# A change to a kernel

A Trainium2 kernel in raw Bass. Each change is traced through the code before it is run; then its result is given, and at the end why.

## The inputs

The reference program's inputs, by name, type and shape:

~~~text
x: float32 [64, 64, 256]
ctx_2048: float32 [64, 64, 256]
itok_BxS_0_1023: int32 [64, 64]
mask_BxS2_bk0: bool [64, 64]
L0_ffn_gate_w: float32 [32, 256]
L0_ffn_gate_bias: float32 [32]
L0_ffn_w1: float32 [32, 256, 128]
L0_ffn_w2: float32 [32, 128, 256]
L0_ffn_w3: float32 [32, 256, 128]
L0_ffn_shared_gate: float32 [256, 256]
L0_ffn_shared_up: float32 [256, 256]
L0_ffn_shared_down: float32 [256, 256]
L1_xattn_Wh: float32 [2, 128, 128]
L1_xattn_wg_w: float32 [256, 256]
L1_xattn_wo_w: float32 [256, 256]
L1_xattn_gn_gamma: float32 [256]
L1_xattn_gn_beta: float32 [256]
L1_ffn_in_gamma: float32 [256]
L1_ffn_in_beta: float32 [256]
L1_ffn_agg_w: float32 [256, 256]
L1_ffn_agg_b: float32 [256]
L1_ffn_pn_gamma: float32 [256]
L1_ffn_pn_beta: float32 [256]
L1_ffn_d1_w: float32 [256, 1024]
L1_ffn_d1_b: float32 [1024]
L1_ffn_d2_w: float32 [1024, 256]
L1_ffn_d2_b: float32 [256]
L1_ffn_bc_w: float32 [256, 256]
L1_ffn_bc_b: float32 [256]
L1_ffn_gate_w: float32 [256, 256]
L1_ffn_gate_b: float32 [256]
L1_ffn_out_gamma: float32 [256]
L1_ffn_out_beta: float32 [256]
L2_xattn_W_kvc: float32 [256, 64]
L2_xattn_W_dq: float32 [256, 96]
L2_xattn_W_uq: float32 [96, 2048]
L2_xattn_W_qr: float32 [96, 1024]
L2_xattn_W_uk: float32 [64, 2048]
L2_xattn_W_kr: float32 [64, 64]
L2_xattn_W_uv: float32 [64, 2048]
L2_xattn_W_o: float32 [2048, 256]
L2_ffn_w1: float32 [704, 256]
L2_ffn_w2: float32 [704, 256]
L2_ffn_w3: float32 [256, 704]
L3_xattn_gamma: float32 []
L3_ffn_gate_w: float32 [8, 256]
L3_ffn_w1: float32 [8, 256, 176]
L3_ffn_w2: float32 [8, 176, 256]
L3_ffn_w3: float32 [8, 256, 176]
L3_ffn_sw1: float32 [256, 176]
L3_ffn_sw2: float32 [176, 256]
L3_ffn_sw3: float32 [256, 176]
~~~

## The kernel

This version passes the check below. Parts that the changes do not touch are left out, as marked.

~~~python
from contextlib import ExitStack
import numpy as np
import concourse.bass as bass
from concourse import mybir
ALU = mybir.AluOpType
ACT = mybir.ActivationFunctionType
AX = mybir.AxisListType
F32 = mybir.dt.float32
BF16 = mybir.dt.bfloat16
I32 = mybir.dt.int32
U32 = mybir.dt.uint32
U8 = mybir.dt.uint8
F32R = mybir.dt.float32r
P = 128
B, S, D = 64, 64, 256
N = B * S
NT = N // P
# ... lines 18 to 26 left out
H2, HD2, KVC, QC, R2, LOOKBACK = 16, 128, 64, 96, 64, 8
# ... lines 28 to 38 left out
LANES = 2
CREDIT = LANES
WIDE = 4
def ready(t, lanes=LANES):
    return t + 1 + lanes
def freed(t):
    return t + 1
# ... lines 46 to 51 left out
def settle(eng, passed):
    eng.sem_inc(passed, 1)
# ... lines 54 to 67 left out
def constants():
    c = np.zeros((P, CONST_W), np.float32)
    def put(name, v, rows=slice(0, P)):
        a, b = CONSTS[name]
        c[rows, a:b] = v
    put("ident", np.eye(P, dtype=np.float32))
    half = R2 // 2
# ... lines 75 to 82 stand in the diff
    gam = (1.0 - 2.0 ** (-5.0 - np.arange(H1, dtype=np.float32))).astype(np.float32)
    expo = np.arange(S, dtype=np.float32)[None, :] - np.arange(S, dtype=np.float32)[:, None]
    dm = np.where(expo[None] <= 0, gam[:, None, None] ** expo[None], 0.0).astype(np.float32)
    dm = dm / np.sqrt(dm.sum(-1))[:, None, :] / np.sqrt(np.float32(HD1))
    put("decay", dm.transpose(1, 0, 2).reshape(S, H1 * S), slice(0, S))
    put("one", 1.0)
    put("diag", (i[None, :] // 8 == i[:, None] // 8).astype(np.float32))
    put("blank", (N + 8 * (i[:, None] % 8) + np.arange(8)[None, :]).astype(np.float32))
# ... lines 91 to 98 left out
def open_sems(nc, ctx, names):
    OPENED.append(names)
    got = {n: nc.alloc_semaphore(f"{n}_{len(OPENED)}") for n in names.split()}
    HELD.extend(got.values())
    return got
# ... lines 104 to 107 left out
def give_credit(pool, sems, names, step=1):
    for n in names.split():
        pool.sem_inc(sems[n], CREDIT * step)
# ... lines 111 to 119 left out
def newton_rstd(nc, c, link, src, mean, rstd, cols, eps):
# ... lines 121 to 124 left out
    row = lambda n: c.small[:, n, cols]
# ... lines 126 to 150 left out
        last = nc.tensor.transpose(bank[:, k * P:(k + 1) * P], src[:, k * P:(k + 1) * P], c.ident)
# ... lines 152 to 154 left out
        self.space, self.at = space, 0
# ... lines 156 to 159 left out
def stage_l0_attention(nc, c):
    with ExitStack() as ctx:
        sb = lambda n, sh, dt=F32: ctx.enter_context(nc.sbuf_tensor(n, sh, dt))
        CTX, LEAD, KR, R, CH = 10, 3, 6, 3, 4
# ... lines 164 to 171 left out
        rot = sb("rot_a", [P, R, 2, P])
# ... lines 173 to 265 left out
        def _(pe):
            def features(t):
                pe.wait_ge(s["xn_ready"], t + 1)
                wait(pe, "feat_copied", t)
                transpose_tile(nc, c, feat, xn[:, t % R, :]).then_inc(s["feat_ready"], 1)
# ... lines 271 to 289 left out
            def scores(t):
                pe.wait_ge(s["feat_copied"], t + 1)
                wait(pe, "x_done", t - 2)
                for b in range(2):
                    q = slice(64 * b, 64 * b + 64)
                    for k in range(DK):
                        last = nc.tensor.matmul(att(t)[q, 0:S], xT[:, t % R, k, q], ctxT[:, t % CTX, k, q],
                                                start=(k == 0), stop=(k == DK - 1))
                last.then_inc(s["scores_ready"], 1)
# ... lines 299 to 317 left out
        def _(act):
# ... lines 319 to 322 left out
            def feat_copy(t):
                act.wait_ge(s["feat_ready"], t + 1)
                wait(act, "scores_ready", t + 1 - R)
                act.copy(xT[:, t % R, :, :].rearrange("p k n -> p (k n)"), feat).then_inc(s["feat_copied"], 1)
            def key_copy(t):
                act.wait_ge(s["keys_ready"], t + 1)
                act.copy(c.kvc[:, t, :], keys(t)[:, P:P + KVC])
                act.copy(c.keysT[0:64, t * P:(t + 1) * P], keys(t)[0:64, 0:P]).then_inc(s["key_copied"], 1)
# ... lines 331 to 335 left out
            def exponent(t):
                act.wait_ge(s["soft_ready"], t + 1)
                wait(act, "probT_ready", t + 1 - R)
# ... lines 339 to 344 left out
            act.copy(gram[:, :, :].rearrange("p h n -> p (h n)"), c.bank[7][:, 0:D]).then_inc(s["a_gram"], 1)
            act.wait_ge(s["a_weights"], 80)
            act.copy(wk[:, :, KVC:P], c.bank[6][:, 0:DK * R2].rearrange("p (k n) -> p k n", k=DK)).then_inc(s["a_wk"], 1)
# ... lines 348 to 350 left out
        def _(dve):
# ... lines 352 to 358 left out
            def norm(t):
# ... lines 360 to 362 left out
                if t == PER:
                    for n in range(1, CH):
                        chunk_stats(n)
                    newton_rstd(nc, c, ch.link, c.bn, c.mean, c.rstd, slice(PER, NT), LN_EPS)
                wait(dve, "feat_ready", t + 1 - R)
                normalize(nc, c, xn[:, t % R, :], t).then_inc(s["xn_ready"], 1)
            def rotate(t):
                if t == 0:
                    dve.wait_ge(s["consts_loaded"], 16)
                dve.wait_ge(s["key_copied"], t + 1)
                wait(dve, "keys_done", t + 1 - R)
# ... lines 374 to 381 stand in the diff
                    ch.link(v.tensor_copy(drop[:, :, :], mask8[:, :, :]))
                    ch.link(v.tensor_reduce(any_valid[:, :], drop[:, :, :], AX.X, ALU.max))
                    ch.link(v.tensor_scalar(drop[:, :, :], drop[:, :, :], 1.0, -NEG, ALU.subtract, ALU.mult))
                dve.wait_ge(s["scores_ready"], t + 1)
                wait(dve, "prob_ready", t + 1 - R)
                ch.link(v.scalar_tensor_tensor(out=sc[:, t % R, :], in0=att(t)[:, 0:S], scalar=D ** -0.5,
                                               in1=drop[:, t, :], op0=ALU.mult, op1=ALU.add))
                v.tensor_reduce(nmax[:, t:t + 1], sc[:, t % R, :], AX.X, ALU.max, negate=True).then_inc(s["soft_ready"], 1)
            sch = Chain(dve, s["stat_chain"])
            def add(t):
# ... lines 392 to 396 left out
                dve.wait_ge(s["read_ready"], t + 1)
                v.scalar_tensor_tensor(out=c.x[:, t, :], in0=att(t)[:, 0:D], scalar=rec[:, t:t + 1], in1=c.x[:, t, :],
                                       op0=ALU.mult, op1=ALU.add).then_inc(s["x_done"], 1)
                dve.wait_ge(s["x_done"], t + 1)
# ... lines 401 to 412 left out
def stage_l0_ffn(nc, c):
    with ExitStack() as ctx:
        sb = lambda n, sh, dt=F32: ctx.enter_context(nc.sbuf_tensor(n, sh, dt))
        NE, LATE, R, GROUP, HALF = NT * E0, NT // 2, 3, 4, NT // 2 * E0
# ... lines 417 to 424 left out
        left = tb_tc[:, 0:NT * (E0 + 4)].rearrange("p (t e) -> p t e", t=NT)
# ... lines 426 to 431 left out
        place, digit = spare[:, 0:HALF], spare[:, HALF:2 * HALF]
# ... lines 433 to 476 left out
        def _(pe):
            def features(t):
                pe.wait_ge(s["xn_ready"], t + 1)
                wait(pe, "feat_copied", t - 1)
                transpose_tile(nc, c, feat(t), xn[:, t % R, :]).then_inc(s["feat_ready"], 1)
# ... lines 482 to 503 left out
            def clear(bank, n, stop):
                return nc.tensor.matmul(bank[:, 0:n], zeros_b[:, 0:P], zeros_b[:, 0:n], start=not stop, stop=stop,
                                        skip_group_check=True)
            def add_counts(t):
                mine = chosen_b[:, t * E0:(t + 1) * E0]
                at = t % LATE
# ... lines 510 to 558 left out
        def _(act):
# ... lines 560 to 565 left out
            def scores(t):
                if t % GROUP == GROUP - 1:
                    g = t // GROUP
                    act.wait_ge(s["logit_ready"], t + 1)
                    nc.scalar.activation(score[:, g * GROUP:(g + 1) * GROUP, :].rearrange("p t e -> p (t e)"),
                                         c.bank[4 + g % 2][:, 0:GROUP * E0], ACT.Sigmoid).then_inc(s["score_ready"], 1)
# ... lines 572 to 598 left out
        def _(dve):
# ... lines 600 to 617 left out
                v.tensor_tensor(c.x[:, t, :], down(t), c.x[:, t, :], ALU.add).then_inc(s["x_done"], 1)
# ... lines 619 to 704 left out
            def number_slots():
# ... lines 706 to 709 left out
                row, tile = (found[:, :, :].rearrange("p (h v) b -> p h v b", v=2)[:, :, n, :] for n in range(2))
# ... lines 711 to 753 left out
        sb = lambda n, sh, dt=F32: ctx.enter_context(nc.sbuf_tensor(n, sh, dt))
# ... lines 755 to 808 left out
            def features(g):
                pe.wait_ge(s[gathered[g % XG]], 16 * (g // XG) + 16)
                wait(pe, "xT_ready", g - 1)
                transpose_tile(nc, c, feat(g), xg[:, g % XG, 0:D]).then_inc(s["feat_ready"], 1)
# ... lines 813 to 826 left out
                nc.tensor.transpose(turned(g), hid[:, g % 2, :], c.ident).then_inc(s["turned_ready"], 1)
# ... lines 828 to 847 left out
            def features(g):
                act.wait_ge(s["feat_ready"], g + 1)
                wait(act, "hidden_ready", g + 1 - XT)
                act.copy(xT[:, g % XT, :], feat(g)).then_inc(s["xT_ready"], 1)
# ... lines 852 to 855 left out
            def copy(g):
                act.wait_ge(s["turned_ready"], g + 1)
                wait(act, "down_ready", g - 1)
                act.copy(hT[:, g % 2, :], turned(g)).then_inc(s["hT_ready"], 1)
# ... lines 860 to 893 left out
        sb = lambda n, sh, dt=F32: ctx.enter_context(nc.sbuf_tensor(n, sh, dt))
# ... lines 895 to 972 left out
                    transpose_tile(nc, c, feat(j), xn[:, j, :]).then_inc(s["feat_ready"], 1)
# ... lines 974 to 1076 left out
def stage_l1_mix(nc, c):
    with ExitStack() as ctx:
        sb = lambda n, sh, dt=F32: ctx.enter_context(nc.sbuf_tensor(n, sh, dt))
# ... lines 1080 to 1087 left out
        pair = lambda p: (2 * p, 2 * p + 1)
# ... lines 1089 to 1172 left out
        def _(dve):
            ch, sch = Chain(dve, s["mix_chain"]), Chain(dve, s["stat_chain"])
            v = nc.vector
            def stats(p):
                dve.wait_ge(s["mixed_ready"], p + 1)
                for a, t in enumerate(pair(p)):
                    last = v.bn_stats(bn[:, t, :], mixed(p)[:, a * D:(a + 1) * D])
                ch.link(last)
                for t in pair(p):
                    last = v.bn_aggr(mv[:, t, :], bn[:, t, :])
                ch.link(last)
                v.tensor_scalar(ve[:, cols(p)], mv[:, cols(p), 1], GN_EPS, None, ALU.add).then_inc(s["var_ready"], 1)
# ... lines 1185 to 1191 left out
                v.tensor_tensor(both, out(p)[:, :], both, ALU.add).then_inc(s["x_done"], 1)
# ... lines 1193 to 1206 left out
def stage_l1_think(nc, c):
    with ExitStack() as ctx:
        sb = lambda n, sh, dt=F32: ctx.enter_context(nc.sbuf_tensor(n, sh, dt))
        M = B
# ... lines 1211 to 1214 left out
        row = {n: first.take(M, 1, D)[:, 0, :] for n in ("in_gamma", "in_beta", "agg_b", "pn_gamma", "pn_beta", "d2_b", "bc_b")}
# ... lines 1216 to 1219 left out
        wqr = then.take(QC, H2, R2); wo = then.take(P, H2, D)
        scale = float(np.float32(1.0) / np.sqrt(np.float32(HD2 + R2)))
# ... lines 1222 to 1241 left out
        both = lambda p: c.bank[SUMS[p % 4]][:, :]
# ... lines 1243 to 1330 left out
        def _(pe):
            def features(t):
                pe.wait_ge(s["xn_ready"], t + 1)
                wait(pe, "feat_copied", t - 1)
                transpose_tile(nc, c, feat(t), xn[:, t, :]).then_inc(s["feat_ready"], 1)
# ... lines 1336 to 1384 left out
            def add_pair(p):
                if p == 0:
                    pe.wait_ge(s["biased_ready"], NT)
                    pe.wait_ge(s["t_added"], 2 + STEPS1)
                    pe.wait_ge(s["feat_copied"], NT)
# ... lines 1390 to 1399 left out
            for h in range(H2):
                r = slice(64 * (h % 2), 64 * (h % 2) + 64)
                hp = h // 2
# ... lines 1403 to 1409 left out
        def _(act):
            def copies(w):
                for t in share(w):
                    act.wait_ge(s["feat_ready"], t + 1)
                    wait(act, "pre_ready", t + 1 - XT)
                    act.copy(xT[:, t % XT, :], feat(t)).then_inc(s["feat_copied"], 1)
            copies(0)
            for n in range(2 + STEPS1):
                copies(n + 1)
                act.wait_ge(s["t_turned"], n + 1)
                act.copy(nT[:, :], c.bank[0][:, 0:DK * M]).then_inc(s["t_turn_copied"], 1)
# ... lines 1421 to 1432 left out
            for g in range(GR):
                act.wait_ge(s["shift_ready"], g + 1)
                for t in group(g):
# ... lines 1436 to 1446 stand in the diff
        def _(dve):
            ch = Chain(dve, s["t_chain"])
            gch = Chain(dve, s["g_chain"])
# ... lines 1450 to 1476 left out
            def features(w):
                for t in share(w):
                    normalize(nc, c, xn[:, t, :], t).then_inc(s["xn_ready"], 1)
# ... lines 1480 to 1487 left out
            dve.sem_inc(s["stats_done"], 1)
# ... lines 1489 to 1514 left out
            v.tensor_tensor(n1[:, :], c.bank[1][0:M, 0:D], row["bc_b"][:, :], ALU.add).then_inc(s["t_added"], 1)
# ... lines 1516 to 1531 left out
            def back(g):
                t = group(g)[-1]
                dve.wait_ge(s["norm_ready"], t + 1)
                gch.link(v.tensor_tensor(gate[:, t, :], gate[:, t, :], wide["out_gamma"][:, :], ALU.mult))
                for t in group(g):
                    if t % WIDE < WIDE - 1:
                        dve.wait_ge(s["gain_ready"], (WIDE - 1) * g + t % WIDE + 1)
                    if g == 0:
                        dve.wait_ge(s["lifted"], NT)
                    last = v.tensor_tensor(c.x[:, t, :], c.x[:, t, :], gate[:, t, :], ALU.add)
                gch.link(last)
                for t in group(g):
                    last = v.bn_stats(c.bn[:, t, :], c.x[:, t, :])
                if g == GR - 2:
                    sch.link(last)
            for g in range(GR + 1):
# ... lines 1548 to 1551 left out
                if g >= 1:
                    back(g - 1)
                if g < GR:
                    middle(g)
def stage_l2_attention(nc, c):
    with ExitStack() as ctx:
        sb = lambda n, sh, dt=F32: ctx.enter_context(nc.sbuf_tensor(n, sh, dt))
# ... lines 1559 to 1578 stand in the diff
            return slice(4 * m, 4 * m + 4)
        def side(n):
            return slice(64 * n, 64 * n + 64)
        def place(h):
            return 4 * (h % 2) + 2 * (h // 2 % 2) + h % 8 // 4
        feat = lambda j: bank(j, 3)[:, 0:D]
        down = lambda j: bank(j, 3)[0:QC, D:D + P]
        @block.gpsimd
        def _(pool):
# ... lines 1588 to 1601 stand in the diff
                                            mx[:, j, heads(n)].unsqueeze(2).broadcast_to([P, HP, S]),
                                            ALU.subtract).then_inc(s["shifted_ready"], 1)
                for n in range(2):
                    pool.wait_ge(s["sum_ready"], halves(t, n))
                    nc.gpsimd.tensor_tensor(sc[:, j, heads(n), :], sc[:, j, heads(n), :],
# ... lines 1607 to 1626 stand in the diff
        @block.tensor
        def _(pe):
            def features(t, j):
                pe.wait_ge(s["xn_ready"], ready(t))
                transpose_tile(nc, c, feat(j), xn[:, j, :]).then_inc(s["feat_ready"], 1)
            def compress(t, j):
                pe.wait_ge(s["feat_copied"], ready(t))
                for k in range(DK):
                    last = nc.tensor.matmul(down(j), wdq[:, k, :], xT[:, j, k * P:(k + 1) * P],
                                            start=(k == 0), stop=(k == DK - 1))
                last.then_inc(s["qc_ready"], 1)
# ... lines 1638 to 1644 stand in the diff
            def turn(t, j, n):
                pe.wait_ge(s["prob_ready"], halves(t, n))
                for m in range(4):
                    hp = 4 * n + m
                    last = nc.tensor.transpose(bank(j, 2 + n)[:, m * P:(m + 1) * P],
                                               sc[:, j, 2 * hp:2 * hp + 2, :].rearrange("p h n -> p (h n)"), c.ident)
                last.then_inc(s["turned_ready"], 1)
            def read(t, j):
                pe.wait_ge(s["kv_ready"], ready(t))
                for n in range(2):
                    pe.wait_ge(s["turned_copied"], halves(t, n))
                    settle(pe, s["read_passed"])
                    for b in range(2):
                        for col in range(2):
                            for row in range(2):
                                m = 4 * n + 2 * col
                                out = bank(j, row)[side(col), n * D:(n + 1) * D].rearrange("p (i k q) -> p i k q", i=2, k=2)
                                last = nc.tensor.matmul(out[:, :, b, :], kv2[side(row), j, b, side(col)],
                                                        scT[side(row), j, m:m + 2, side(b)], start=True, stop=True)
                                if (n, b, col) == (1, 1, 1):
                                    last.then_inc(s["read_ready"], 1)
            def project(t, j):
                for row in range(2):
                    pe.wait_ge(s["read_copied"], halves(t, row))
                    for hp in (2 * row, 2 * row + 1, 4 + 2 * row, 5 + 2 * row):
# ... lines 1670 to 1687 stand in the diff
                if left > 2:
                    features(t + 2, j)
                turn(t, j, 0)
                if left > 2:
                    compress(t + 2, j)
# ... lines 1693 to 1707 stand in the diff
            step(NT - 2, 0, 2)
            step(NT - 1, 1, 1)
        @block.scalar
        def _(act):
            def norm(t):
                if t >= NT:
                    return
                act.wait_ge(s["feat_ready"], freed(t))
                nc.scalar.activation(xn[:, t % 2, :], c.x[:, t, :], ACT.Identity, bias=c.shift[:, t:t + 1],
                                     scale=c.rstd[:, t:t + 1]).then_inc(s["xn_ready"], 1)
            def features(t):
                if t >= NT:
                    return
                act.wait_ge(s["feat_ready"], ready(t))
                act.wait_ge(s["qc_ready"], freed(t))
                act.copy(xT[:, t % 2, :], feat(t % 2)).then_inc(s["feat_copied"], 1)
            def compress(t):
                if t >= NT:
                    return
                act.wait_ge(s["qc_ready"], ready(t))
                act.wait_ge(s["q_ready"], freed(t))
                act.copy(qcT[:, t % 2, :], down(t % 2)).then_inc(s["qc_copied"], 1)
            def exponent(t, j):
                for n in range(2):
                    act.wait_ge(s["shifted_ready"], halves(t, n))
                    nc.scalar.activation(sc[:, j, heads(n), :], sc[:, j, heads(n), :], ACT.Exp).then_inc(s["exp_ready"], 1)
            def turned(t, j, n):
                act.wait_ge(s["read_ready"], halves(t - LANES, 1))
                act.wait_ge(s["turned_ready"], halves(t, n))
                act.copy(scT[:, j, four(n), :].rearrange("p h n -> p (h n)"),
                         bank(j, 2 + n)[:, :]).then_inc(s["turned_copied"], 1)
            def read(t, j):
                act.wait_ge(s["out_ready"], freed(t))
                act.wait_ge(s["read_ready"], halves(t, 1))
                for row in range(2):
# ... lines 1743 to 1755 stand in the diff
                    return
                act.wait_ge(s["read_ready"], halves(t - LANES, 1))
                for b in range(2):
                    for row in range(2):
                        last = act.copy(kv2[side(row), j, b, :].rearrange("p (c n) -> p c n", c=2),
                                        at_tile(c.kvc, t)[side(b), :].unsqueeze(1).broadcast_to([64, 2, 64]))
# ... lines 1762 to 1784 stand in the diff
        def _(dve):
            v = nc.vector
# ... lines 1787 to 1799 stand in the diff
                dve.wait_ge(s["turned_ready"], halves(t - LANES, n))
                ch.link(v.scalar_tensor_tensor(out=sc[:, j, heads(n), :], scalar=NEG, op0=ALU.mult, op1=ALU.add,
                                               in0=at_tile(c.drop, t).unsqueeze(1).broadcast_to([P, HP, S]),
                                               in1=bank(j, n)[:, :].rearrange("p (h n) -> p h n", h=HP)))
                v.tensor_reduce(mx[:, j, heads(n)], sc[:, j, heads(n), :], AX.X, ALU.max).then_inc(s["max_ready"], 1)
            def sums(t, j, n):
                ch = Chain(dve, s["summed"], 2 * t + n)
                dve.wait_ge(s["exp_ready"], halves(t, n))
                ch.link(v.tensor_reduce(sm[:, j, heads(n)], sc[:, j, heads(n), :], AX.X, ALU.add))
                v.reciprocal(sm[:, j, heads(n)], sm[:, j, heads(n)]).then_inc(s["sum_ready"], 1)
            def back(t, j):
                dve.wait_ge(s["out_ready"], ready(t))
                v.tensor_tensor(at_tile(c.x, t), bank(j, 2)[:, 0:D], at_tile(c.x, t), ALU.add).then_inc(s["x_done"], 1)
            def stats(t):
                dve.wait_ge(s["x_done"], ready(t))
                v.bn_stats(at_tile(c.bn, t), at_tile(c.x, t))
            def step(t, j):
                for n in range(2):
                    maxima(t, j, n)
                stats(t - 1)
                for n in range(2):
                    sums(t, j, n)
                rope(t + 1, 1 - j)
                back(t, j)
            def softened(t, j):
                for n in range(2):
                    maxima(t, j, n)
                for n in range(2):
                    sums(t, j, n)
            sch = Chain(dve, s["stat_chain"])
            finish_stats(nc, c, sch, LATE4, c.shift)
            dve.sem_inc(s["stats_done"], 1)
            rope(0, 0)
            softened(0, 0)
            rope(1, 1)
            back(0, 0)
            with dve.Fori(0, NT // 2 - 1) as i:
                step(2 * i + 1, 1)
                step(2 * i + 2, 0)
            softened(NT - 1, 1)
            dve.wait_ge(s["sum_ready"], halves(NT - 1, 1))
            finish_stats(nc, c, sch, EARLY)
            back(NT - 1, 1)
            stats(NT - 2)
            stats(NT - 1)
def stage_l2_ternary(nc, c):
    with ExitStack() as ctx:
        sb = lambda n, sh, dt=F32: ctx.enter_context(nc.sbuf_tensor(n, sh, dt))
        IN, GROUPS, LAST = 4, NT // 4, FT2 - 1
        W, TAIL = IN * P, HID2 - (FT2 - 1) * P
# ... lines 1850 to 1853 left out
        s = open_sems(nc, ctx, "stat_chain p_xq p_high p_low p_keys p_values p_ones p_stored0 p_stored1 p_loaded m_loaded pad_set wgate_ready wup_ready wtail_ready "
# ... lines 1855 to 1869 left out
        def _(sp):
            sp.dma_start(c.gam3[:, :], c.d["gamma3"].broadcast_to([P, 1])).then_inc(s["m_loaded"], 16)
# ... lines 1872 to 1882 left out
            for n in range(BUF3):
# ... lines 1884 to 1889 left out
                for b, base in enumerate(BASE3):
                    q_rows = batch_rows(c.q_parts, n, b).unsqueeze(1)
                    sp.dma_start(whole(c.q3[base:base + ROWS3, n, :]),
                                 q_rows.broadcast_to([2 * DQ3, 2, H3 * D])).then_inc(s["p_loaded"], 16)
# ... lines 1894 to 1898 left out
        def _(pool):
# ... lines 1900 to 1911 left out
            def fixed_rows(t):
                for n, (a, value) in enumerate(((c.k3, 1.0), (c.q3, 0.0))):
                    for m, base in enumerate(BASE3):
                        at = slice(base + ROWS3, base + 2 * ROWS3)
# ... lines 1916 to 1918 left out
            def hidden_low(g, f):
# ... lines 1920 to 1922 left out
                at = rows(f)
# ... lines 1924 to 1927 left out
            def prepare(t):
# ... lines 1929 to 1933 left out
                elif t == 2 * BUF3 + 4:
# ... lines 1935 to 1937 left out
                    for i in range(4):
                        sums = DQ3 * (i ^ 1)
# ... lines 1940 to 1950 left out
        def _(pe):
            def features(g):
                pe.wait_ge(s["xn_ready"], IN * (g + 1))
                if g:
                    pe.wait_ge(s["xlow_ready"], DK * g)
                for k in range(DK):
                    for i in range(IN):
                        last = nc.tensor.transpose(feat(k)[:, i * P:(i + 1) * P], xn[:, i, k * P:(k + 1) * P], c.ident)
                    last.then_inc(s["feat_ready"], 1)
# ... lines 1960 to 1965 left out
            def upward(g, f):
# ... lines 1967 to 1975 left out
                for n, (dst, done, w_ready) in enumerate(((gate(f), "gate_ready", "wgate_ready"), (up(f), "up_ready", "wup_ready"))):
                    if (g, f) == (0, 0):
                        pe.wait_ge(s[w_ready], 1)
                    at = f * P
# ... lines 1980 to 2007 left out
        def _(act):
# ... lines 2009 to 2019 left out
            def hidden_high(g, f):
# ... lines 2021 to 2023 left out
                at = rows(f)
# ... lines 2025 to 2050 left out
        def _(dve):
# ... lines 2052 to 2062 left out
            def hidden(g, f):
# ... lines 2064 to 2068 left out
                at = rows(f)
# ... lines 2070 to 2118 left out
def stage_l3_attention(nc, c):
    with ExitStack() as ctx:
        sb = lambda n, sh, dt=F32: ctx.enter_context(nc.sbuf_tensor(n, sh, dt))
        R = ROWS3
        BUF, LEAD, QU = BUF3, 2, 4
# ... lines 2124 to 2141 left out
        scores = lambda r: c.bank[r % NP1]
# ... lines 2143 to 2158 left out
        def place(t, i, r):
            return BASE3[r % 2], t % BUF, (QU * (r // 2) + i) * D
# ... lines 2161 to 2183 left out
        def _(sp):
# ... lines 2185 to 2205 left out
            def lay_rows(a):
                sp.wait_ge(s["rows_ready"], tile_ready(a.t))
                settle(sp, s["sp_passed"])
                for b, base in enumerate(BASE3):
                    at = slice(base + TOP_ROW3, base + TOP_ROW3 + 2)
# ... lines 2211 to 2301 left out
                pool.wait_ge(s["x_done"], tile_ready(a.t) - 1)
# ... lines 2303 to 2307 left out
                nc.gpsimd.tensor_tensor(at_tile(c.x, a.t), at_tile(c.x, a.t), on[:, 0, :], ALU.add).then_inc(s["x_done"], 1)
# ... lines 2309 to 2434 left out
            def maxima(a, i, r):
                if i == 0 and r == 0:
                    dve.wait_ge(s["max_turned"], tile_ready(a.t) - BUF)
                    dve.wait_ge(s["max_split"], tile_ready(a.t) - BUF)
                dve.wait_ge(s["scores_ready"], unit_ready(a.t, i, r))
                at = 2 * (QU * (r // 2) + i)
                v.tensor_reduce(mx[:, a.n, r % 2, 0, at:at + 2], scores(r)[:, :].rearrange("p (a n) -> p a n", a=2), AX.X,
                                ALU.max, negate=True).then_inc(s["max_ready"], 1)
# ... lines 2443 to 2451 left out
            def stats(a):
                dve.wait_ge(s["x_done"], tile_ready(a.t))
                v.bn_stats(at_tile(c.bn, a.t), at_tile(c.x, a.t))
# ... lines 2455 to 2481 left out
def stage_l3_moe(nc, c):
    with ExitStack() as ctx:
        sb = lambda n, sh, dt=F32: ctx.enter_context(nc.sbuf_tensor(n, sh, dt))
# ... lines 2485 to 2523 left out
        scores = c.bank[3][:, 0:WIDE * E3]
        counts = c.bank[3][:, 64:64 + (WIDE + 1) * E3].rearrange("p (a e) -> p a e", e=E3)
        slot = lambda t: t % (RING * WIDE)
        tiles = lambda i: range(WIDE * i, WIDE * i + WIDE)
# ... lines 2528 to 2613 left out
        def _(pe):
# ... lines 2615 to 2649 left out
                    pe.wait_ge(s["feat_copied"], tile(u) + 1)
# ... lines 2651 to 2665 left out
            def features(n):
                pe.wait_ge(s[got_in[n % GOT]], 16 * (n // GOT) + 16)
                wait(pe, "xT_ready", n - 1)
                transpose_tile(nc, c, feat(n), got[:, n % GOT, 0:D]).then_inc(s["feat_ready"], 1)
# ... lines 2670 to 2715 left out
        def _(act):
# ... lines 2717 to 2728 left out
            def copy(u):
                act.wait_ge(s["turned_ready"], u + 1)
                wait(act, "down_ready", u - 1)
                act.copy(hT[:, u % 2, :], turned(u)).then_inc(s["hT_ready"], 1)
            def features(n):
                act.wait_ge(s["feat_ready"], n + 1)
                wait(act, "hidden_ready", FIRST + n - 2)
                act.copy(xT[:, n % 3, :], feat(n)).then_inc(s["xT_ready"], 1)
# ... lines 2737 to 2759 left out
        def _(dve):
# ... lines 2761 to 2784 left out
            def place(i):
# ... lines 2786 to 2805 left out
            def tables():
# ... lines 2807 to 2812 left out
                at, step = 0, 1
                while step < E3:
                    v.tensor_copy(ends[:, 1 - at, 0:step], ends[:, at, 0:step])
                    ch.link(v.tensor_tensor(ends[:, 1 - at, step:E3], ends[:, at, step:E3], ends[:, at, 0:E3 - step], ALU.add))
                    at, step = 1 - at, 2 * step
# ... lines 2818 to 2923 left out
def first_layers(nc, c):
    with ExitStack() as keys:
        c.keysT = keys.enter_context(nc.sbuf_tensor("keysT", [P, N], F32))
# ... lines 2927 to 2967 left out
        sb = lambda n, sh, dt=F32: ctx.enter_context(nc.sbuf_tensor(n, sh, dt))
        c.bank = [ctx.enter_context(nc.psum_tensor(f"bank{k}", [P, 512], F32)) for k in range(8)]
# ... lines 2970 to 2977 left out
        c.ident, c.cos, c.sin, c.before, c.iota = (part(n) for n in ("ident", "cos", "sin", "before", "iota"))
# ... lines 2979 to 2991 left out
def lay_out(inputs):
# ... lines 2993 to 3014 left out
    for n in ("in_gamma", "in_beta", "agg_b", "pn_gamma", "pn_beta", "d1_b", "d2_b", "bc_b", "gate_b",
              "out_gamma", "out_beta"):
        a["f1_" + n] = f["L1_ffn_" + n].reshape(1, -1)
    a["f1_d1_b"] = f["L1_ffn_d1_b"].reshape(HID1 // P, P).T
    for n in ("agg_w", "d1_w", "d2_w", "bc_w", "gate_w"):
        a["f1_" + n] = f["L1_ffn_" + n]
    a.update({
        "wdq": f["L2_xattn_W_dq"],
# ... lines 3023 to 3029 stand in the diff
        "g3w": f["L3_ffn_gate_w"].T,
        "e3w1": f["L3_ffn_w1"], "e3w2": f["L3_ffn_w2"], "e3w3": f["L3_ffn_w3"],
        "s3w1": f["L3_ffn_sw1"], "s3w2": f["L3_ffn_sw2"], "s3w3": f["L3_ffn_sw3"],
    })
    return {k: np.ascontiguousarray(v) for k, v in a.items()}
# ... lines 3035 to 3045 left out
~~~

## The check

Each version is built for the chip and then run in the instruction-level simulator with its race detector on. The run must end, and the outputs must be finite and agree with the reference within bounds. A version can fail by a data race, a semaphore race, a deadlock, NaN or inf, wrong values, a read of memory that it has not written, or a refusal by the build. The simulator fills memory that was never written with NaN and refuses most reads of bytes that still belong to an earlier tile.

## Change 1, to the kernel above

~~~diff
--- before.py
+++ after.py
@@ -75,8 +75,8 @@
     inv_freq = (np.float32(1.0) / np.float32(10000.0) ** (np.arange(half, dtype=np.float32) / np.float32(half))).astype(np.float32)
     ang = (np.arange(S, dtype=np.float32)[:, None] * inv_freq).astype(np.float32)
     cos, sin = (np.tile(f(ang).T.astype(np.float32), (1, 2)) for f in (np.cos, np.sin))
-    put("cos", np.concatenate([cos, cos]), slice(64, 128))
-    put("sin", np.concatenate([sin, -sin]), slice(64, 128))
+    put("cos", np.concatenate([cos] * 4))
+    put("sin", np.concatenate([sin] * 4))
     i = np.arange(P)
     put("before", (i[:, None] < i[None, :]).astype(np.float32))
     put("iota", np.arange(64, dtype=np.float32)[None, :])
@@ -374,8 +374,8 @@
                 kr = keys(t)[:, 0:P]
                 v.tensor_tensor(rot[64:P, t % R, 0, :], kr[64:P, :], c.cos[64:P, :], ALU.mult)
                 v.tensor_tensor(rot[96:P, t % R, 1, :], kr[64:96, :], c.sin[64:96, :], ALU.mult)
-                v.tensor_tensor(rot[64:96, t % R, 1, :], kr[96:P, :], c.sin[96:P, :],
-                                ALU.mult).then_inc(s["rot_ready"], 1)
+                v.scalar_tensor_tensor(out=rot[64:96, t % R, 1, :], in0=kr[96:P, :], scalar=-1.0, in1=c.sin[96:P, :],
+                                       op0=ALU.mult, op1=ALU.mult).then_inc(s["rot_ready"], 1)
             def soften(t):
                 if t == 0:
                     dve.wait_ge(s["a_masks"], 32)
@@ -1436,11 +1436,10 @@
                     nc.scalar.activation(gate[:, t, :], summed(t), ACT.Identity, bias=shift[:, t:t + 1],
                                          scale=rs_g[:, t:t + 1]).then_inc(s["norm_ready"], 1)
             act.wait_ge(s["l_weights"], 144)
-            act.mul(c.wq[:, :, KVC:P], wqr, scale)
+            act.mul(c.wq[:, H2 // 2:H2, :].rearrange("p h n -> p (h n)"), wqr.rearrange("p h n -> p (h n)"), scale)
             act.wait_ge(s["l_pre"], 1)
             for n in range(2):
-                act.mul(c.wq[:, 8 * n:8 * n + 8, 0:KVC],
-                        c.bank[6 + n][0:QC, :].rearrange("p (h n) -> p h n", h=8), scale)
+                act.mul(c.wq[:, 4 * n:4 * n + 4, :].rearrange("p h n -> p (h n)"), c.bank[6 + n][0:QC, :], scale)
             for n in range(4):
                 act.copy(c.wvo[:, 2 * n:2 * n + 2, :].rearrange("p h n -> p (h n)"), c.bank[2 + n][:, :])
         @block.vector
@@ -1559,20 +1558,18 @@
         HP = H2 // 2
         wdq, wq, wvo = c.wdq, c.wq, c.wvo
         xn = sb("xn_l", [P, LANES, D]); xT = sb("xT_l", [P, LANES, D]); qcT = sb("qcT", [QC, LANES, P])
-        q = sb("q_l", [P, LANES, H2, P]); rot = sb("rot_l", [P, LANES, H2, P])
-        key = sb("key_l", [P, LANES, P]); kv2 = sb("kv2", [P, LANES, 2, P])
+        q = sb("q_l", [P, LANES, HP, P]); qa = sb("qa_l", [P, LANES, HP, P]); rot = sb("rot_l", [P, LANES, HP, P])
+        key = sb("key_l", [P, LANES, P]); key_r = sb("key_r_l", [P, LANES, 2, 2, S]); kv2 = sb("kv2", [P, LANES, 2, P])
         sc = sb("sc_l", [P, LANES, H2, S]); scT = sb("scT_l", [P, LANES, HP, P])
         mx = sb("mx_l", [P, LANES, H2]); sm = sb("sm_l", [P, LANES, H2])
         rd = sb("rd_l", [P, LANES, HP, P])
-        s = open_sems(nc, ctx, "stat_chain stats_done read_passed xn_ready feat_ready feat_copied qc_ready qc_copied q_ready "
+        s = open_sems(nc, ctx, "stat_chain stats_done read_passed abs_passed key_zero xn_ready feat_ready feat_copied qc_ready qc_copied q_ready "
                       "nope_copied rope_done rope_added kv_ready key_ready scores_ready max_ready shifted_ready exp_ready sum_ready prob_ready turned_ready "
                       "turned_copied read_ready read_copied out_ready x_done masked summed")
         def bank(j, n): return c.bank[4 * j + n]
         block = ctx.enter_context(nc.Block())
         def halves(t, n):
             return 2 * t + n + 1 + 2 * CREDIT
-        def quarters(t, m):
-            return 4 * t + m + 1 + 4 * CREDIT
         def heads(n):
             return slice(n * HP, n * HP + HP)
         def four(m):
@@ -1588,14 +1585,10 @@
             give_credit(pool, s, "xn_ready feat_ready feat_copied qc_ready qc_copied q_ready nope_copied "
                         "kv_ready key_ready out_ready x_done")
             give_credit(pool, s, "scores_ready max_ready shifted_ready exp_ready sum_ready prob_ready "
-                        "turned_ready turned_copied read_ready read_copied", 2)
-            give_credit(pool, s, "rope_done rope_added", 4)
-            def key_copy(t, j):
-                pool.wait_ge(s["rope_added"], quarters(t - 1, 3))
-                pool.wait_ge(s["scores_ready"], halves(t - LANES, 1))
-                nc.gpsimd.tensor_copy(key[:, j, :], c.keysT[:, bass.ds(t * P, P)]).then_inc(s["key_ready"], 1)
+                        "turned_ready turned_copied read_ready read_copied rope_done rope_added", 2)
+            nc.gpsimd.memset(key_r[:, :, :, :, :], 0.0).then_inc(s["key_zero"], 1)
             def softmax(t, j):
-                pool.wait_ge(s["rope_added"], quarters(t, 3))
+                pool.wait_ge(s["rope_added"], halves(t, 1))
                 for n in range(2):
                     pool.wait_ge(s["max_ready"], halves(t, n))
                     nc.gpsimd.tensor_tensor(sc[:, j, heads(n), :], sc[:, j, heads(n), :],
@@ -1607,20 +1600,16 @@
                                             sm[:, j, heads(n)].unsqueeze(2).broadcast_to([P, HP, S]),
                                             ALU.mult).then_inc(s["prob_ready"], 1)
             def rope_add(t, j):
-                pool.wait_ge(s["key_ready"], ready(t))
                 pool.wait_ge(s["prob_ready"], halves(t - 1, 1))
-                for m in range(4):
-                    pool.wait_ge(s["rope_done"], quarters(t, m))
-                    nc.gpsimd.tensor_tensor(q[64:P, j, four(m), :], q[64:P, j, four(m), :], rot[64:P, j, four(m), :],
+                for m in range(2):
+                    pool.wait_ge(s["rope_done"], halves(t, m))
+                    nc.gpsimd.tensor_tensor(q[:, j, four(m), :], q[:, j, four(m), :], rot[:, j, four(m), :],
                                             ALU.add).then_inc(s["rope_added"], 1)
-            key_copy(0, 0)
             rope_add(0, 0)
             with pool.Fori(0, NT // 2 - 1) as i:
                 for j in range(2):
-                    key_copy(2 * i + j + 1, 1 - j)
                     softmax(2 * i + j, j)
                     rope_add(2 * i + j + 1, 1 - j)
-            key_copy(NT - 1, 1)
             softmax(NT - 2, 0)
             rope_add(NT - 1, 1)
             softmax(NT - 1, 1)
@@ -1638,7 +1627,7 @@
             def queries(t, j):
                 pe.wait_ge(s["qc_copied"], ready(t))
                 pe.wait_ge(s["x_done"], freed(t))
-                for h in range(H2):
+                for h in (*range(HP, H2), *range(HP)):
                     last = nc.tensor.matmul(bank(j, h // 4)[:, (h % 4) * P:(h % 4 + 1) * P], wq[:, h, :],
                                             qcT[:, j, :], start=True, stop=True)
                 last.then_inc(s["q_ready"], 1)
@@ -1670,18 +1659,29 @@
                         last = nc.tensor.matmul(bank(j, 2)[:, 0:D], rd[:, j, hp, :], wvo[:, hp, :],
                                                 start=(hp == 0), stop=(hp == HP - 1))
                 last.then_inc(s["out_ready"], 1)
-            def scores(t, j):
-                pe.wait_ge(s["nope_copied"], ready(t))
-                pe.wait_ge(s["key_ready"], ready(t))
-                for h in range(H2):
-                    if h % 4 == 0:
-                        pe.wait_ge(s["rope_added"], quarters(t, h // 4))
-                    for b in range(2):
-                        r = slice(64 * b, 64 * b + 64)
-                        last = nc.tensor.matmul(bank(j, h // 8)[r, place(h) * S:(place(h) + 1) * S],
-                                                q[:, j, h, r], key[:, j, r], start=True, stop=True)
-                    if h % 8 == 7:
-                        last.then_inc(s["scores_ready"], 1)
+            def latent_scores(t, j, swap):
+                if swap == 0:
+                    pe.wait_ge(s["nope_copied"], ready(t))
+                    pe.wait_ge(s["key_ready"], ready(t))
+                    settle(pe, s["abs_passed"])
+                for n in range(4):
+                    for row in range(2):
+                        m = row ^ swap
+                        hp = 4 * m + n
+                        at = place(2 * hp + row) * S
+                        for b in range(2):
+                            nc.tensor.matmul(bank(j, m)[side(b), at:at + S], qa[side(row), j, hp, side(b)],
+                                             key[side(row), j, side(b)], start=True, stop=False, skip_group_check=True)
+            def rope_scores(t, j):
+                for m in range(2):
+                    pe.wait_ge(s["rope_added"], halves(t, m))
+                    for n in range(4):
+                        hp = 4 * m + n
+                        for b in range(2):
+                            pair = bank(j, m)[side(b), :].rearrange("p (c k n) -> p k c n", c=2, k=4)[:, place(2 * hp), :, :]
+                            last = nc.tensor.matmul(pair, q[:, j, hp, side(b)], key_r[:, j, b, :, :],
+                                                    start=False, stop=True, skip_group_check=True)
+                    last.then_inc(s["scores_ready"], 1)
             def step(t, j, left=3):
                 if left > 1:
                     queries(t + 1, 1 - j)
@@ -1693,15 +1693,20 @@
                     pe.wait_ge(s["qc_copied"], ready(t + 2))
                 turn(t, j, 1)
                 read(t, j)
+                if left > 1:
+                    latent_scores(t + 1, 1 - j, 0)
                 project(t, j)
                 if left > 1:
-                    scores(t + 1, 1 - j)
+                    latent_scores(t + 1, 1 - j, 1)
+                    rope_scores(t + 1, 1 - j)
             for t in range(2):
                 features(t, t)
-            for t in range(2):
-                compress(t, t)
+            compress(0, 0)
             queries(0, 0)
-            scores(0, 0)
+            latent_scores(0, 0, 0)
+            compress(1, 1)
+            latent_scores(0, 0, 1)
+            rope_scores(0, 0)
             with pe.Fori(0, NT // 2 - 1) as i:
                 step(2 * i, 0)
                 step(2 * i + 1, 1)
@@ -1743,13 +1748,25 @@
                     pairs = rd[:, j, :, :].rearrange("p (n r i) q -> p r n (i q)", n=2, r=2)
                     act.copy(pairs[:, row, :, :],
                              bank(j, row)[:, :].rearrange("p (n k) -> p n k", n=2)).then_inc(s["read_copied"], 1)
+            def key_copy(t, j):
+                if t >= NT:
+                    return
+                act.wait_ge(s["scores_ready"], halves(t - LANES, 1))
+                tile_keys = c.keysT[:, t * P:t * P + P]
+                for n in range(2):
+                    for x in range(2):
+                        at = 64 * x + 32 * n
+                        act.copy(key_r[at:at + 32, j, :, n, :],
+                                 tile_keys[64 + 32 * x:96 + 32 * x, :].rearrange("p (b n) -> p b n", b=2))
+                    last = act.copy(key[side(n), j, :], tile_keys[0:64, :])
+                last.then_inc(s["key_ready"], 1)
             def nope(t, j):
                 if t >= NT:
                     return
                 act.wait_ge(s["q_ready"], ready(t))
                 act.wait_ge(s["scores_ready"], halves(t - LANES, 1))
-                for m in range(4):
-                    last = act.copy(q[0:64, j, four(m), :].rearrange("p h n -> p (h n)"), bank(j, m)[0:64, :])
+                for m in range(2):
+                    last = act.copy(qa[:, j, four(m), :].rearrange("p h n -> p (h n)"), bank(j, m)[:, :])
                 last.then_inc(s["nope_copied"], 1)
             def values(t, j):
                 if t >= NT:
@@ -1762,23 +1779,26 @@
                 last.then_inc(s["kv_ready"], 1)
             norm(0)
             norm(1)
+            act.wait_ge(s["key_zero"], 1)
+            key_copy(0, 0)
             features(0)
             features(1)
             norm(2)
             compress(0)
-            compress(1)
             act.wait_ge(s["stats_done"], 1)
             nope(0, 0)
+            compress(1)
             values(0, 0)
             for t in range(NT):
                 j = t % 2
+                key_copy(t + 1, 1 - j)
                 exponent(t, j)
                 features(t + 2)
                 turned(t, j, 0)
                 compress(t + 2)
+                nope(t + 1, 1 - j)
                 turned(t, j, 1)
                 read(t, j)
-                nope(t + 1, 1 - j)
                 values(t + 1, 1 - j)
                 norm(t + 3)
         @block.vector
@@ -1787,13 +1807,13 @@
             def rope(t, j):
                 dve.wait_ge(s["q_ready"], ready(t))
                 dve.wait_ge(s["scores_ready"], halves(t - LANES, 1))
-                for m in range(4):
-                    raw = bank(j, m)[:, :].rearrange("p (h n) -> p h n", h=4)
-                    tab = lambda ap, a, b: ap[a:b, :].unsqueeze(1).broadcast_to([b - a, 4, P])
-                    v.tensor_tensor(q[64:P, j, four(m), :], raw[64:P], tab(c.cos, 64, P), ALU.mult)
-                    v.tensor_tensor(rot[96:P, j, four(m), :], raw[64:96], tab(c.sin, 64, 96), ALU.mult)
-                    v.tensor_tensor(rot[64:96, j, four(m), :], raw[96:P], tab(c.sin, 96, P),
-                                    ALU.mult).then_inc(s["rope_done"], 1)
+                for m in range(2):
+                    raw = bank(j, 2 + m)[:, :].rearrange("p (h n) -> p h n", h=4)
+                    tab = lambda ap, at: ap[at, :].unsqueeze(1).broadcast_to([at.stop - at.start, 4, P])
+                    v.tensor_tensor(q[:, j, four(m), :], raw, tab(c.cos, slice(0, P)), ALU.mult)
+                    v.tensor_tensor(rot[side(1), j, four(m), :], raw[side(0)], tab(c.sin, side(0)), ALU.mult)
+                    v.scalar_tensor_tensor(out=rot[side(0), j, four(m), :], in0=raw[side(1)], scalar=-1.0, in1=tab(c.sin, side(1)),
+                                           op0=ALU.mult, op1=ALU.mult).then_inc(s["rope_done"], 1)
             def maxima(t, j, n):
                 ch = Chain(dve, s["masked"], 2 * t + n)
                 dve.wait_ge(s["scores_ready"], halves(t, n))
@@ -3023,7 +3043,7 @@
         "wuqT": f["L2_xattn_W_uq"].reshape(QC, H2, HD2).transpose(2, 1, 0),
         "wukT": f["L2_xattn_W_uk"].reshape(KVC, H2, HD2).transpose(2, 1, 0),
         "wuvT": f["L2_xattn_W_uv"].reshape(KVC, H2, HD2).transpose(2, 1, 0),
-        "wqr": f["L2_xattn_W_qr"].reshape(QC, H2, R2),
+        "wqr": f["L2_xattn_W_qr"].reshape(QC, H2 // 2, 2, 2, R2 // 2).transpose(0, 1, 3, 2, 4).reshape(QC, H2, R2),
         "wo2": f["L2_xattn_W_o"].reshape(H2, HD2, D).transpose(1, 0, 2),
         "t1": f["L2_ffn_w1"].T, "t2": f["L2_ffn_w2"].T, "t3": f["L2_ffn_w3"].T,
         "gamma3": f["L3_xattn_gamma"].reshape(1, 1),
~~~

### Trace

1. Inventory in diff order.
   - `constants`: `cos`/`sin` now fill all 128 rows, and the negated half is gone.
   - L0 `rotate`: rot[64:96] takes scalar -1.0.
   - L1 think: c.wq is packed as latent pairs in slots 0..7 and rope pairs in slots 8..15.
   - L2 tensors: q and rot shrink to HP slots; qa and key_r are new. Semaphores `abs_passed` and `key_zero` are new, and `quarters` goes.
   - Pool: `key_copy` is removed, key_r gets a memset, and `rope_add` runs in 2 halves over all partitions.
   - PE: `queries` order changes; `scores` splits into `latent_scores` (two swaps) and `rope_scores`; the prologue is reordered.
   - ACT: `key_copy` is added, `nope` copies two banks, and the loop order changes.
   - DVE: `rope` reads banks 2 and 3.
   - `lay_out`: wqr is permuted.

2. Constants and L0. Does any sign change? Rows 96..127 held -sin; now `scalar=-1.0` multiplies `kr[96:P]` and then +sin. The product is the same. Rows 64..95 were already +sin. The operands are one PSUM and one SBUF tensor starting at the same partition. Closed.

3. Weight packing. wqr is 16 x 64 = 1024 columns, and slots 8..15 of wq are 8 x 128 = 1024. `bank[6 + n][0:QC, :]` is 512 columns into `4n:4n+4`, so slot hp holds head 2hp in columns 0..63 and head 2hp+1 in 64..127. The transpose (0,1,3,2,4) gives each rope pair the order half, head, 32 lanes: rows 0..31 even/low, 32..63 odd/low, 64..95 even/high, 96..127 odd/high. Rotation: `rot[side(1)]` = low x sin, and `rot[side(0)]` = -high x sin. That agrees with the old rule.

4. Keys. In `key_copy`, at = 64x+32n takes keysT rows 64+32x, so half x of head n lands where q has it. Block n of key_r has zeros in the other head's rows. Who writes those zeros? The pool memset, with `act.wait_ge(s["key_zero"], 1)` before the first copy. Later copies touch the same rows, so the zeros survive. Reuse: `key_copy(t)` waits on halves(t-2, 1), raised after the last `rope_scores(t-2)` matmul; at t=2 that is 2*0+1+1+4 = 6, credit 4 plus 2 increments. All reads of key and key_r for t-2 precede it on PE, whose matmuls complete in order. Closed.

5. Semaphore counts. `rope_done` and `rope_added` get credit 4 and two increments per tile. rope_add(0) waits for 5 and 6, reached by DVE's two. In the middle, t=7: 19 and 20, after 4+14 prior plus two. For t=NT-1 the values are 2NT+3 and 2NT+4, the final total. `softmax` waits on halves(t, 1) of the same count. These match.

6. Start-up hang? PE runs features 0 and 1, compress(0), queries(0), then latent(0,0,0) waits for `nope_copied` 3. ACT runs norms, key_copy(0), features, norm(2), compress(0), nope(0), then compress(1). PE issues compress(1,1) after latent(0,0,0), which nope(0) unlocks, and ACT's compress(1) comes after nope(0). No cycle. In the loop, nope(t+1) sits before turned(t,j,1); it needs q_ready(t+1), issued first in PE's step(t), and compress(t+2), issued before turn(t,j,1). PE's latent(t+1) follows read(t), which ACT can serve in that order. At the last tile, nope(NT) and key_copy(NT) return. Closed.

7. Bank hazards. Does `latent_scores` write banks 0/1 while something reads them? nope(t) is their reader, waited through `nope_copied`; rope now reads only banks 2/3. queries(t+1) waits `x_done` freed(t+1) = t+2 = ready(t-1), so back(t-1) has left bank 2. features(t+2) overwrites bank 3 after rope_scores(t), which waited `rope_added` and hence `rope_done`. Closed.

8. Row tiles. At swap 0, row 0 goes to bank m=0 and row 1 to m=1; at swap 1 the mapping flips. Do two row tiles meet in one bank? project(t), or compress(1,1) in the prologue, uses other rows and separates the swaps, and MATMULs complete in program order. No collision is found in the printed order.

9. Column placement. place(0..7) = 0,4,2,6,1,5,3,7. The rearranged `pair` at k=place(2hp) takes blocks k and 4+k, the places of heads 2hp and 2hp+1. Shapes are 64 x 2 x 64 against rhs 2 x 64. Consistent.

10. Accumulation bits. Is the latent partial sum still marked written when `rope_scores` adds with `start=False`? Each latent matmul has `start=True, stop=False, skip_group_check=True`. The Trainium skill's PSUM page says such a start clears the written bits of the whole 2 KiB bank on the quadrants written, whatever columns it targets. Take tile 0, bank(0,0), side(0). Swap 0: n=0 writes block 0 and sets its bits; n=1 writes block 2 and clears block 0's bits; n=2 writes block 1; n=3 writes block 3. Swap 1, row 1: blocks 4, 6, 5, 7, each clearing the rest. At the end only block 7 (head 7) has set bits. Data remains in the other seven blocks, bits clear.

11. Consequence in `rope_scores`. n=0 writes blocks 0 and 4 with `start=False`; the bits are clear, so the rope score overwrites the latent score. n=1 and n=2 behave alike. n=3 overwrites block 3 and adds only on block 7. Bank 1 repeats this: only head 15 accumulates. No later start falls between, and side(1) behaves alike. So 14 of 16 heads lose their latent term for every tile, t=0, 7 and NT-1 alike. `skip_group_check` removes the group check and supplies no bits. Before the change each score was one matmul with K=128, so nothing accumulated across starts. In L0 FFN, `clear` starts a bank once with zeros, a different scheme.

12. Space: q and rot drop from 32 KiB to 16, qa adds 8 and key_r 2, so use falls. The operand starts used here, 0/32/64/96, are legal. The two added semaphores do not bring a visible limit.

13. Weighing. Orders, credits and layouts close. The fault of steps 10 and 11 occurs on every schedule and leaves finite scores made mostly of the rope part, so the softmax weights should come out wrong. The remaining doubt is how closely the simulator clears bits bank-wide and how wide the bounds are. The forecast is wrong values.

Verdict before the run: it gives wrong values (chance of passing: 27 in 100).

### Result

The version failed with a data race.

~~~text
PsumBankConflict: PSUM bank conflict (core 0): PE WRITE(bank1) and the earlier PE WRITE(bank1) both use PSUM bank 1, partitions 0-31, and nothing orders them: the earlier instruction is PE instruction #2148 and engine PE is only synchronized with PE instructions through #2133. PSUM collision: two Tensor Engine matmuls from different row tiles (stationary operands at SBUF partitions 64 and 0, tiling mode 64x64) write the same PSUM bank quadrant (partitions 0-63 and 0-63) without ordering. The PE array runs different row tiles of one tiling mode concurrently; on trn2 this is NRT error 1004 (PSUM_COLLISION) at 4 or more fp32 columns per matmul and silently wrong sums at 1-2 columns.
Prior Instruction I-8853 :  PE Matmult out=[dt.float32@bank1_set+448:[[512, 64], [1, 64]]] in=[dt.float32@key_l_set+16384:[[256, 64], [1, 64]], dt.float32@qa_l_set+131968:[[2048, 64], [1, 64]]] start_tensor_calc=True stop_tensor_calc=False tile_size=(64, 64) tile_position=(64, 0) 
Current Instruction I-8858 :  PE Matmult out=[dt.float32@bank1_set:[[512, 64], [1, 64]]] in=[dt.float32@key_l_set:[[256, 64], [1, 64]], dt.float32@qa_l_set+512:[[2048, 64], [1, 64]]] start_tensor_calc=True stop_tensor_calc=False tile_size=(64, 64) tile_position=(0, 0) 
~~~

## Trying a fix

The message pairs two PE writes of bank 1. The earlier, #2148, is swap 0 of tile 0: row 1, n=3, b=0, tile position 64, block 7 (+448). The current one is swap 1: row 0, n=0, m=1, tile position 0, block 0. Between them stands only `compress(1, 1)`, which waits for nothing from those matmuls, so step 8's appeal to program order fails; in the loop `project` stands there. The set-off is `m = row ^ swap`. PE needs a counted completion of both row tiles before swap 1. A wait at its head serves both call sites and keeps the packing. Each row tile's last matmul is to increment here, as `read` does, with `settle` after the wait. The `start=True` fault of steps 10 and 11 is mended too: only the first write per bank and side may start.

~~~diff
--- before.py
+++ after.py
@@ -1564,5 +1564,5 @@
         mx = sb("mx_l", [P, LANES, H2]); sm = sb("sm_l", [P, LANES, H2])
         rd = sb("rd_l", [P, LANES, HP, P])
-        s = open_sems(nc, ctx, "stat_chain stats_done read_passed abs_passed key_zero xn_ready feat_ready feat_copied qc_ready qc_copied q_ready "
+        s = open_sems(nc, ctx, "stat_chain stats_done read_passed abs_passed abs_done key_zero xn_ready feat_ready feat_copied qc_ready qc_copied q_ready "
                       "nope_copied rope_done rope_added kv_ready key_ready scores_ready max_ready shifted_ready exp_ready sum_ready prob_ready turned_ready "
                       "turned_copied read_ready read_copied out_ready x_done masked summed")
@@ -1586,5 +1586,5 @@
                         "kv_ready key_ready out_ready x_done")
             give_credit(pool, s, "scores_ready max_ready shifted_ready exp_ready sum_ready prob_ready "
-                        "turned_ready turned_copied read_ready read_copied rope_done rope_added", 2)
+                        "turned_ready turned_copied read_ready read_copied rope_done rope_added abs_done", 2)
             nc.gpsimd.memset(key_r[:, :, :, :, :], 0.0).then_inc(s["key_zero"], 1)
             def softmax(t, j):
@@ -1664,5 +1664,7 @@
                     pe.wait_ge(s["nope_copied"], ready(t))
                     pe.wait_ge(s["key_ready"], ready(t))
-                    settle(pe, s["abs_passed"])
+                else:
+                    pe.wait_ge(s["abs_done"], halves(t, 1))
+                settle(pe, s["abs_passed"])
                 for n in range(4):
                     for row in range(2):
@@ -1671,6 +1673,9 @@
                         at = place(2 * hp + row) * S
                         for b in range(2):
-                            nc.tensor.matmul(bank(j, m)[side(b), at:at + S], qa[side(row), j, hp, side(b)],
-                                             key[side(row), j, side(b)], start=True, stop=False, skip_group_check=True)
+                            last = nc.tensor.matmul(bank(j, m)[side(b), at:at + S], qa[side(row), j, hp, side(b)],
+                                                    key[side(row), j, side(b)], start=(swap == 0 and n == 0), stop=False,
+                                                    skip_group_check=True)
+                        if swap == 0 and n == 3:
+                            last.then_inc(s["abs_done"], 1)
             def rope_scores(t, j):
                 for m in range(2):
~~~

Swap 1 now waits for both row tiles' last matmuls: credit 4 plus two per tile gives 2t+6, exactly `halves(t, 1)`, already issued, so no deadlock. One start per bank and side clears all bits; later blocks overwrite and set theirs, and rope then adds to all eight. The risks are one more semaphore, the switch from 64-row tiles to the full-row rope matmuls, and an unseen layout fault. These leave a pass likelier than not. Chance of passing: 77 in 100.

The patched version passed the check.

The run confirms that the race is gone and the outputs agree; the patched version was not run on a chip. The b=1 matmul of swap 0's row 1, n=3 also stands between the two reported writes, besides `compress(1, 1)`. The wait orders swap 1 after both row tiles of swap 0, which cures the collision, and gives up any overlap between the passes. The packing stays. The `start` change passed only together with the wait, so neither hunk, nor the second `settle`, is proven alone.

## Why change 1 failed

The message and the Trainium skill's PSUM page give the rule: software must order two row tiles of one tiling mode that write one bank and quadrant. Before the change every score was one matmul over all 128 rows, with `start=True, stop=True`, so no two row tiles met there and nothing was added across starts.

The bits have a rule too, from the same page: a start clears them over the whole bank on the quadrants written, and a later matmul without one overwrites where the bit is clear and adds where it is set.

The hazard class is real on a chip (error 1004), and 64 columns is above the threshold. Whether this pair would overlap on a chip, with full-row matmuls issued between the two, was not run.

The trace in hindsight. Step 8 went wrong. It asked the right question, then closed it with "uses other rows and separates the swaps, and MATMULs complete in program order". `compress` and `project` read `xT[:, ...]` and `rd[:, ...]`, which do not confine them to other rows, and they wait on nothing that follows swap 0's completion. Completion order does not prevent overlap. The `settle` under `if swap == 0`, with no wait at all in swap 1, and the flip in `row ^ swap` showed it before the run.

Steps 10 and 11 name a second fault that the skill's zero-region rule supports, though the run stopped before showing it. The patched version removes it with `start=(swap == 0 and n == 0)`; the `start=True` form was not run with the wait in place. One detail of step 11 is wrong: in bank 1 swap 1 is row 0, whose last start is head 14 at place 3, so head 14 keeps its latent term, not head 15. The count of 14 lost heads stands.

To carry over. Where matmuls of two different row tiles of one tiling mode write one bank x quadrant, as when a K=128 matmul is split into 64-row tiles whose target banks are swapped between passes, look for a completion wait or an explicit drain between them. Matmuls placed between them and in-order completion are not such a wait.
